# A change to a kernel

A Trainium2 kernel in Tile. Each change is traced through the code before it is run; then its result is given, and at the end why.

## The inputs

From the reference program:

~~~python
kernel_name = 'mk_cond_seq_d4_seqx_r8_4514a8'
~~~

The reference program's inputs, by name, type and shape:

~~~text
x: float32 [32, 128, 144]
cond_1152: float32 [32, 144]
L0_cond_w_mod: float32 [144, 864]
L0_cond_b_mod: float32 [864]
L0_cond_w_qkv: float32 [144, 432]
L0_cond_b_qkv: float32 [432]
L0_cond_g_q: float32 [9]
L0_cond_g_k: float32 [9]
L0_cond_w_proj: float32 [144, 144]
L0_cond_b_proj: float32 [144]
L0_cond_w1: float32 [144, 576]
L0_cond_b1: float32 [576]
L0_cond_w2: float32 [576, 144]
L0_cond_b2: float32 [144]
L1_cond_P: float32 [144, 64]
L1_cond_W: float32 [2016, 144]
L1_cond_b: float32 [2016]
L2_cond_W_qkv: float32 [144, 432]
L2_cond_b_qkv: float32 [432]
L2_cond_W_proj: float32 [144, 144]
L2_cond_b_proj: float32 [144]
L2_cond_W_fc1: float32 [144, 576]
L2_cond_b_fc1: float32 [576]
L2_cond_W_fc2: float32 [576, 144]
L2_cond_b_fc2: float32 [144]
L2_cond_W_ada: float32 [144, 864]
L2_cond_b_ada: float32 [864]
L3_cond_w_adaln: float32 [144, 864]
L3_cond_b_adaln: float32 [864]
L3_cond_w_qkv: float32 [144, 432]
L3_cond_b_qkv: float32 [432]
L3_cond_w_proj: float32 [144, 144]
L3_cond_b_proj: float32 [144]
L3_cond_w_gate: float32 [144, 4]
L3_cond_w1: float32 [4, 144, 576]
L3_cond_b1: float32 [4, 576]
L3_cond_w2: float32 [4, 576, 144]
L3_cond_b2: float32 [4, 144]
~~~

## The kernel

This version passes the check below. Parts that the changes do not touch are left out, as marked.

~~~python
from collections import defaultdict
from contextlib import ExitStack
import concourse.bass as bass
import concourse.tile as tile
from concourse import mybir
from concourse._compat import with_exitstack
F32 = mybir.dt.float32
U32 = mybir.dt.uint32
I32 = mybir.dt.int32
AF = mybir.ActivationFunctionType
ALU = mybir.AluOpType
AX = mybir.AxisListType
PSUM = bass.MemoryType.PSUM
DRAM = bass.MemoryType.DRAM
B, T, C = 32, 128, 144
KH = C // 2
CM, CR = 128, 16
NH, HD = 16, 9
FF = 4 * C
NFC = 5
# ... lines 21 to 31 stand in the diff
NSQ = 18
NSQ1 = 4
KP = 80
NB2 = B // 2
SH_A, SH_M, SC_A, SC_M = range(4)
MODC = 4 * (CM + 32)
SLOT = 16
ONE = HD
RSQRT = 0x5F3759DF
TINY = 2.0**-60
MASKED = 2.0**90
ROWS = (0, 2, 1, 3)
K_ID, K_MASK, K_TRI, K_UNIT, K_SU, K_I2, K_SGN = 0, 128, 130, 194, 258, 402, 546
K_THR = K_SGN + D
K_WTS = K_THR + 2 * NSQ
K_ONES = K_WTS + 2 * NSQ
K_END = K_ONES + D
@with_exitstack
def tile_kernel(ctx: ExitStack, tc: tile.TileContext, a: dict, out: bass.AP):
    nc = tc.nc
    ctx.enter_context(tc.manual_schedule())
    const = ctx.enter_context(tc.tile_pool(name="const", bufs=1))
    small = ctx.enter_context(tc.tile_pool(name="small", bufs=4))
    work = ctx.enter_context(tc.tile_pool(name="work", bufs=2))
    dram = ctx.enter_context(tc.tile_pool(name="dram", bufs=1, space=DRAM))
    ps_o = ctx.enter_context(tc.tile_pool(name="ps_o", bufs=1, space=PSUM))
    ps_m = ctx.enter_context(tc.tile_pool(name="ps_m", bufs=7, space=PSUM))
    def bank(shape, name):
        n = 1
        for s in shape[1:]:
            n *= s
        t = ps_m.tile([128, 512], F32, tag="m", name=name)
        v = t[: shape[0], :n]
        if len(shape) == 3:
            v = v.rearrange("p (a b) -> p a b", b=shape[2])
        elif len(shape) == 4:
            v = v.rearrange("p (a b c) -> p a b c", b=shape[2], c=shape[3])
        return v
    cst = const.tile([128, K_END], F32, name="cst")
    ident = cst[:, K_ID : K_ID + 128]
    rmask = cst[:, K_MASK : K_MASK + 2]
    x_sb = const.tile([128, B, C], F32, name="x_sb")
    def load_x(g):
        nc.sync.dma_start(
            x_sb[:, g * G : (g + 1) * G, :],
            a["x"][g * G : (g + 1) * G].rearrange("b t c -> t b c"),
        )
    def load(pool, name, q=None):
        t = pool.tile(list(a[name].shape), F32, name=name)
        (q or nc.sync).dma_start(t, a[name])
# ... lines 82 to 87 stand in the diff
    pe = prep.enter_context(tc.tile_pool(name="prep_expm", bufs=1))
    pw34 = pe.tile([128, 2, NB2, D], F32, name="pow34")
    def mat(name, tag=None):
        tag = tag or name
        if tag in ("pow1", "pow2"):
            at0 = MLP_COLS + 1024 * (tag == "pow2")
            return mlps[:, at0 : at0 + 1024].rearrange("p (b d) -> p b d", d=D)
        if tag in ("pow3", "pow4"):
            return pw34[:, int(tag == "pow4")]
        if tag in ("hi", "even_lo"):
            at0 = 4 + 2 * (tag == "hi")
            t = hid[:, at0 : at0 + 2].rearrange("p a i t -> p (a i t)")
            return t.rearrange("p (b d) -> p b d", d=D)
        return pe.tile([128, NB2, D], F32, tag=tag, name=name)
    def load_wmod(l, tags):
        w = []
        for k, tag in enumerate(tags):
            t = mat(f"{l}_wmod{k}", tag).rearrange("p b d -> p (b d)")[:KP, : MODC + 2 * C]
            nc.sync.dma_start(t, a[f"{l}_wmod"][:, k, :])
            w.append(t)
        return w
    cond = pp.tile([B, C], F32, name="cond")
    at = pp.tile([128, C + D], F32, name="at")
    nc.sync.dma_start(cond, a["cond"])
    nc.scalar.dma_start(cst[:, :K_UNIT], a["consts"][:, :K_UNIT])
    nc.scalar.dma_start(at[:, C:], a["consts"][:, K_UNIT:K_SU])
    nc.gpsimd.memset(at[D:, :C], 0.0)
# ... lines 115 to 127 left out
    def views(t, n1, n2):
        p = Block()
        p.w1, p.w1R = t[:, : n1 * 128], t[:, n1 * 128 : n1 * 256]
        p.w2 = t[:, n1 * 256 : n1 * 256 + n2 * C].rearrange("p (m c) -> p m c", c=C)
        return p
# ... lines 133 to 155 left out
    half = const.tile([128, 1], F32, name="half")
    nc.vector.memset(half, 0.5)
    before = const.tile([128, E, E], F32, name="before")
# ... lines 159 to 163 left out
    def ring(shape, name, n, fill):
        bufs = []
# ... lines 166 to 170 left out
        def take():
# ... lines 172 to 174 left out
    def zeros(t):
        nc.gpsimd.memset(t, 0.0)
    def fill_v(t):
        nc.gpsimd.memset(t, 0.0)
        tv = t.rearrange("p (q r) s -> p q r s", r=2)
# ... lines 180 to 199 left out
    def rows4(i):
        return slice(32 * i, 32 * i + 32)
    gates = dram.tile([3, 2, B * C], F32, name="gates")
    modM, modR = [], []
    def modulations(n):
# ... lines 205 to 207 left out
        ps = bank([128, 8, B], f"ps_mod{n}")
        for c in range(8):
            at0 = (c % 4) * (CM + 32)
            for r in range(1 if c < 4 else 4):
                m, at1 = (CM, at0) if c < 4 else (32, at0 + CM)
                for k in range(2):
                    rows = slice(0, KH + k)
# ... lines 215 to 224 left out
    def layer_gates(n):
        w = w_mods[n]
        psg = bank([B, 2, C], f"ps_gate{n}")
        for c in range(2):
            for k in range(2):
                rows = slice(0, KH + k)
# ... lines 231 to 240 left out
    def load_gates(layer, g, n):
        t = work.tile([128, G, C], F32, tag=f"gates{n}", name=f"gates_{layer}_{g}_{n}")
        nc.sync.dma_start(
            t.rearrange("p b c -> p (b c)"),
            gates[layer, n, g * G * C : (g + 1) * G * C].partition_broadcast(128),
        )
        return t
# ... lines 248 to 252 left out
    def prep_qr():
        ala = pq.tile([128, D], F32, name="ala")
        tri = cst[:, K_TRI : K_TRI + D]
        for j in range(D):
# ... lines 257 to 262 left out
            row = small.tile([128, C + 1], F32, tag="qrr", name=f"qrr{j}", bufs=2)
            s = small.tile([128, 8], F32, tag="qr", name=f"qr{j}")
            d, n2, nrm, den, rec = (s[:, i : i + 1] for i in range(5))
# ... lines 266 to 301 left out
        ps = bank([D, D], "ps_yr")
# ... lines 303 to 306 left out
        ps = bank([128, C + 1], "ps_uT")
        for h in range(2):
            rows = slice(h * D, (h + 1) * D)
# ... lines 310 to 319 left out
        ps = bank([128, 2, D], "ps_u")
# ... lines 321 to 324 left out
    def prep_expm():
# ... lines 326 to 335 left out
        for t in range(2):
            ps = bank([128, 512], f"ps_a{t}")
            for k in range(2):
                rows = slice(0, KH + k)
# ... lines 340 to 367 left out
        nc.vector.tensor_reduce(rs_, am, AX.X, ALU.add, apply_absolute_value=True)
        yield
        ps = bank([NB2, 2, D], "ps_norm")
# ... lines 371 to 398 left out
        ps = bank([128, NB2, NSQ + 1], "ps_vals")
        ones = cst[:NB2, K_ONES : K_ONES + D]
# ... lines 401 to 404 left out
        more = pe.tile([1, 1], mybir.dt.int32, name="more")
# ... lines 406 to 510 left out
    st = defaultdict(dict)
    gr = defaultdict(dict)
    def of(s):
        layer, b = divmod(s, B)
        return layer, b, (layer, b // G), b % G
# ... lines 516 to 520 left out
            bs = small.tile([128, 6], F32, tag="st", name=f"st_{kind}_{s}")
# ... lines 522 to 540 left out
        layer, b, g, i = of(s)
# ... lines 542 to 546 left out
        sh, sc = (SH_A, SC_A) if kind == "a" else (SH_M, SC_M)
        ps = bank([128, 2, T], f"ps_hT_{kind}_{s}")
# ... lines 549 to 561 left out
    def by_token(g, kind, i0, n, w, wR, name, rest_first=False):
# ... lines 563 to 572 left out
        ps = bank([128, n, w.shape[1]], f"{name}_{i0}")
# ... lines 574 to 615 left out
    def qk0_project(s):
        layer, b, g, i = of(s)
        ps = by_token0(g, i, 1, L0.wqk, L0.wqkR, f"ps_qk_{g[1]}")[:, 0, :]
        raw = work.tile(QS, F32, tag="qkraw", name=f"qkraw_{s}")
        sq = work.tile(QS, F32, tag="qksq", name=f"qksq_{s}", bufs=1)
# ... lines 621 to 649 left out
    def qk0_T(s):
        layer, b, g, i = of(s)
# ... lines 652 to 654 left out
        ps = bank([128, 4, T], f"ps_qkT_{s}")
# ... lines 656 to 662 left out
    def values(g, i0, n, rest_first=False):
        p = PARAMS[g[0]]
        if g[0] == 0:
            ps = by_token0(g, i0, n, p.wv, p.wvR, f"ps_v_{g[1]}")
            pss, copy = [ps.rearrange("p b c -> p (b c)")], nc.scalar.copy
        else:
            pss = yield from by_token(g, "a", i0, n, p.wv, p.wvR, f"ps_v_{g[0]}_{g[1]}", rest_first)
            copy = nc.vector.tensor_copy
        pair = take_v()
# ... lines 672 to 674 left out
        for i, ps in enumerate(pss):
            v = pair[:, 2 * m * i : 2 * m * (i + 1), :].rearrange("p (q r) s -> p q (r s)", r=2)
            src = ps.rearrange("p (q r d) -> p q r d", r=2, d=HD)
# ... lines 678 to 682 left out
    def largest(s):
        layer, b, g, i = of(s)
# ... lines 685 to 690 left out
    def scores(s, w, n):
        mm = ([], [])
        if s is not None:
            layer, b, g, i = of(s)
# ... lines 695 to 699 left out
            for t in range(2):
                for e in range(2):
                    rows = rows4(2 * n + e)
                    o = ps[e].rearrange("p (r t k) -> p r t k", r=2, t=2)[:, :, t, :]
                    mm[0].append((o, qT[rows, t, cols], kT[rows, :, t, cols]))
        if w is not None:
            layer, b, g, i = of(w)
# ... lines 707 to 709 left out
            for k in range(4):
                for e in range(2):
                    rows = rows4(2 * (1 - n) + e)
                    mm[1].append((pw[e][:, k * T : (k + 1) * T], kT[rows, k, cols], q2[rows, k % 2, :]))
        order = []
# ... lines 715 to 718 left out
        if s is not None:
            nmv = st[s]["nm"].rearrange("p (q s) -> p q s", s=SLOT)
            for e, view in enumerate(ps):
                at0 = 4 * n + 2 * e
# ... lines 723 to 747 left out
        on = work.tile([128, 2, T], F32, tag="on", name=f"on_{s}")
        nc.scalar.copy(on, po)
        st[s]["on"] = on
    def sums(s):
        po = st[s]["ot"][:, : 2 * T].rearrange("p (t q) -> p t q", t=2)
        for t in range(2):
            nc.tensor.transpose(po[:, t, :], st[s]["on"][:, t, :], ident)
        den = po.rearrange("p t (s c) -> p t s c", c=SLOT)[:, :, :, ONE]
# ... lines 756 to 761 left out
        on = st[s].pop("on").rearrange("p t q -> p (t q)")
# ... lines 763 to 779 left out
        nc.vector.tensor_tensor(oT, st[s].pop("on"), po, ALU.mult)
        st[s]["oT"] = oT
    sums_later = []
    def residual(b, ps, gate, name, later=False):
        def add():
            nc.gpsimd.tensor_tensor(x_sb[:, b, :], x_sb[:, b, :], t, ALU.add)
# ... lines 786 to 791 left out
    def project_out(s):
        layer, b, g, i = of(s)
        oT, w = st[s].pop("oT"), PARAMS[layer].wproj
        ps = bank([128, C], f"ps_pj_{s}")
# ... lines 796 to 798 left out
    def fc1(g, p, name, m, to, rest_first):
        hM, hR = gr[g]["hM_m"], gr[g]["hR_m"]
        pss = [bank([128, G, T], f"ps_h_{name}_{m + i}") for i in range(len(to))]
        cols = [slice(128 * (m + i), 128 * (m + i) + 128) for i in range(len(to))]
        tiles = [rows4((m + i) % 3) for i in range(len(to))]
        yield from both(
            [(ps, p.w1[:, c], hM) for ps, c in zip(pss, cols)],
            [(ps, p.w1R[r, c], hR[r]) for ps, c, r in zip(pss, cols, tiles)],
            rest_first,
        )
        t = small.tile([128, 1], F32, tag="gelu", name=f"gelu_{name}_{m}", bufs=1)
        nc.scalar.activation(t, half, AF.Gelu_apprx_tanh)
        for ps, i in zip(pss, to):
            n = 64 if g[0] < 2 and i == SHARED else 128
            nc.scalar.activation(hid[:n, i], ps[:n], AF.Gelu_apprx_tanh)
    def fc2(g, w2, i, first, name):
        ps = bank([128, C], f"ps_f_{name}")
        for m in range(NFC):
            at0 = first + m if m < NFC - 1 else SHARED
# ... lines 818 to 823 left out
        ps = fc2(g, MLPS[g[0]].w2, i, 0, f"{g[0]}_{b}")
        residual(b, ps, gr[g]["gm"][:, i, :], f"m_{g[0]}_{b}")
    def rotate_T(n):
        xM = work.tile([128, G, T], F32, tag="xM", name=f"xM_{n}", bufs=1)
        xR = work.tile([128, G, T], F32, tag="xR", name=f"xR_{n}", bufs=1)
        ps = bank([128, G, T], f"ps_xT_{n}")
        for i in range(G):
            nc.tensor.transpose(ps[:, i, :], x_sb[:, n * G + i, :CM], ident)
        nc.scalar.copy(xM, ps)
        ps = bank([128, G, T], f"ps_xR_{n}")
        for i in range(G):
            xr = take_xr()
            nc.gpsimd.tensor_copy(xr[:, :CR], x_sb[:, n * G + i, CM:])
            nc.tensor.transpose(ps[:, i, :], xr, ident)
        nc.scalar.copy(xR, ps)
        gr["rot", n] = xM, xR
    def rotate_in(n):
        xM, xR = gr.pop(("rot", n))
        ps = bank([128, 2, T], f"ps_z_{n}")
        for u, x in ((uM, xM), (uR, xR)):
            for h in range(2):
                nc.tensor.matmul(
                    ps[h * D : (h + 1) * D], u, x[:, 2 * h : 2 * h + 2, :],
                    start=u is uM, stop=u is uR,
                )
        zT = work.tile([128, 8, T], F32, tag="pr", name=f"zT_{n}", bufs=4)[:, :2, :]
        nc.scalar.copy(zT, ps)
        gr["rot", n] = zT
    def rotate(n):
        zT = gr.pop(("rot", n))
        for i in (0, 2, 1, 3):
            b, rows = n * G + i, slice(i // 2 * D, i // 2 * D + D)
            ps = bank([128, C], f"ps_d_{b}")
            nc.tensor.matmul(
# ... lines 858 to 863 stand in the diff
        ps = bank([128, T], f"ps_g_{g[1]}")
        for w, h in ((L3.wgate, hM), (L3.wgateR, hR)):
            for i in range(G):
                nc.tensor.matmul(ps[rows4(i)], w, h[:, i, :], start=h is hM, stop=h is hR)
        lgT = late.tile([128, T], F32, tag="lgT", name=f"lgT_{g[1]}")
        nc.scalar.copy(lgT, ps)
        yield
        ps = bank([128, 128], f"ps_gT_{g[1]}")
        nc.tensor.transpose(ps, lgT, ident)
        nc.vector.tensor_copy(lg, ps.rearrange("p (i e) -> p i e", i=G)[:, :, :E])
    def expert_ranks(g):
# ... lines 875 to 881 stand in the diff
        eq = small.tile(sh4, F32, tag="eq", name=f"eq_{g[1]}", bufs=2)
        other = lg.unsqueeze(2).to_broadcast(sh4)
        own = lg.unsqueeze(3).to_broadcast(sh4)
        nc.vector.tensor_tensor(gt, other, own, ALU.is_gt)
        nc.vector.tensor_tensor(eq, other, own, ALU.is_equal)
# ... lines 887 to 960 stand in the diff
        PARAMS[1] = load_attn(late, "L2", q)
        load_mlp("L2", MLP_COLS)
# ... lines 963 to 983 stand in the diff
    def without_means():
        nc.vector.tensor_scalar(g2, gqk[:, 0:1], gqk[:, 1:2], None, ALU.mult)
        wm = pp.tile([128, 32], F32, name="wm")
        for w in (L0.wqk, L0.wqkR):
            wh = w.rearrange("p (s d) -> p s d", d=HD)
            nc.vector.tensor_reduce(wm, wh, AX.X, ALU.add)
            nc.vector.tensor_scalar(wm, wm, 1.0 / HD, None, ALU.mult)
            nc.vector.tensor_tensor(wh, wh, wm.unsqueeze(2).to_broadcast([128, 32, HD]), ALU.subtract)
    def first_gates():
        layer_gates(0)
        w_mods.append(load_wmod("L3", ("pow1", "pow2")))
    prep_last = None
    rot_T = []
    def prepare_qr(tick, gap):
        nonlocal prep_qr, prep_last, qr_rest
        if late is not None:
            return
        if qr_rest:
            if tick < 0:
                pieces = {"e": 1, "stats": 2}
            else:
                pieces = {"a": 1, "t": 2, "den": 1, "y1": 1, "y2": 1}
            for _ in range(pieces.get(gap, 0)):
                next(prep_qr)
                qr_rest -= 1
        elif prep_qr:
            if next(prep_qr, 0) == 0:
# ... lines 1011 to 1023 left out
    GAP = 3
    first = (0, B + GAP, 2 * B + GAP)
    at_tick = {first[l] + b: l * B + b for l in range(3) for b in range(B)}
    gaps = defaultdict(list)
    stats = defaultdict(list)
    def put(tick, gap, f, *args):
        gaps[tick, gap].append((f, args))
    def put2(tick, gap, to, f, *args):
        halves = []
        def first_half():
            halves.append(f(*args))
            next(halves[0])
        def second_half():
            for _ in halves[0]:
                pass
        put(tick, gap, first_half)
        put(tick, to, second_half)
    for layer in range(3):
        ahead = 5 if layer == 0 else 6
        for n in range(NG):
            g = (layer, n)
            t0 = first[layer] + n * G
# ... lines 1046 to 1076 left out
            if layer == 0:
                for i in (0, 2):
                    put(t0 + i // 2, "b", lambda g=g, i=i: list(values(g, i, 2)))
            elif layer == 1:
                put2(t0, "stats", "b", values, g, 0, 2, True)
                put2(t0 + 1, "stats", "b", values, g, 2, 2, True)
            else:
                put2(t0, "y2", "y2", values, g, 0, 2, True)
                put2(t0 + 1, "den", "pre1", values, g, 2, 2)
            if layer:
                put2(t0 - 2, "c", "c", qk_chunks, g)
                if g == (1, 0):
                    put(t0 - 2, "y2", qk_masked, g)
                for r in (1, 0):
                    if layer == 2 and n > 2:
                        for t in range(2):
                            put(t0 - 2 + (r == 0), "z", qk_mask, g, nc.gpsimd, t, r)
                    elif g != (1, 0):
                        put(t0 - 1, "a", qk_mask, g, nc.gpsimd, 0, r)
                        put(t0 - 1, "b0", qk_mask, g, nc.scalar, 1, r)
            if layer == 0:
                put2(t0 + 10, "stats", "b", mlp1, g, 0, (0, 1, 2), True)
                put2(t0 + 11, "d", "d", mlp1, g, 3, (3, SHARED), False)
                for i in range(G):
                    put(t0 + 12 + i // 2, "bd"[i % 2], mlp2, g, i)
            elif layer == 1:
                put2(t0 + 8, "c", "c", mlp1, g, 0, (0, 1, 2), True)
                put2(t0 + 9, "c", "c", mlp1, g, 3, (3, SHARED), True)
# ... lines 1105 to 1133 stand in the diff
            prepare_qr(tick, gap)
            prepare_expm(tick, gap)
        if gap == ("t" if tick < 0 else "e" if tick < first[1] else "stats") and tick in stats:
            ln_stats(stats.pop(tick))
        for f, args in gaps.pop((tick, gap), ()):
# ... lines 1139 to 1152 stand in the diff
        fill(tick, "e")
        fill(tick, "t")
        scores(s0, s1, 0)
        fill(tick, "stats")
        if s2 is not None:
            weigh(s2)
        fill(tick, "b0")
        fill(tick, "b")
        fill(tick, "den")
        joined = tick >= first[1]
        if s2 is not None and not joined:
            sums(s2)
        fill(tick, "pre1")
        if s2 is not None and joined:
            sums_by_blocks(s2)
        scores(s0, s1, 1)
        fill(tick, "c")
        if s2 is not None and not joined:
            divide_T(s2)
        fill(tick, "y1")
        if s2 is not None and not joined:
            divide(s2)
        fill(tick, "y2")
        fill(tick, "y3")
        if not joined:
            fill(tick, "d")
        if s0 is not None:
# ... lines 1180 to 1217 left out
def kernel(**inputs):
# ... lines 1219 to 1221 left out
    inputs = {k: np.asarray(v) for k, v in inputs.items()}
    arrays = {"x": inputs["x"], "cond": inputs["cond_1152"]}
# ... lines 1224 to 1233 left out
    def main_and_rest(name, w, b, n):
        arrays[name] = np.ascontiguousarray(w[:CM])
        rest = np.zeros((4, 32, w.shape[1]), w.dtype)
# ... lines 1237 to 1239 left out
    for name, (wqkv, bqkv, wproj, bproj) in _ATTN.items():
        w, b = inputs[wqkv], inputs[bqkv]
        src = (HD * h[:, None] + d).ravel()
        if name == "L0":
            to = (HD * (8 * ht + 2 * hj + hr)[:, None] + d).ravel()
            n = C
        else:
            to = ((128 * ht + 32 * hj + SLOT * hr)[:, None] + d).ravel()
            n = 256
        wqk, bqk = np.zeros((C, 2 * n), w.dtype), np.zeros(2 * n, w.dtype)
        for i in range(2):
            wqk[:, i * n + to] = w[:, i * C + src]
            bqk[i * n + to] = b[i * C + src]
        if name != "L0":
            bqk[n + 128 * ht + 32 * hj + SLOT * hr + ONE + ht] = 1.0
        main_and_rest(f"{name}_wqk", wqk, bqk, 1 if name == "L0" else 4)
        main_and_rest(f"{name}_wv", w[:, 2 * C :], b[2 * C :], 1 if name == "L0" else 4)
        wp = np.zeros((128, 2, C), w.dtype)
        wp[((32 * hj + SLOT * hr)[:, None] + d).ravel(), np.repeat(ht, HD)] = inputs[wproj][src]
        wp[ONE, 0] = inputs[bproj]
        arrays[f"{name}_wproj"] = wp
    def mlp(name, w1, b1, w2):
        rest = np.zeros((128, w1.shape[1]), w1.dtype)
        for m in range(w1.shape[1] // 128):
            k, cols = m % 3, slice(128 * m, 128 * m + 128)
            rest[32 * k : 32 * k + CR, cols] = w1[CM:, cols]
            rest[32 * k + CR, cols] = b1[cols]
        w2 = w2.reshape(-1, 128, C).transpose(1, 0, 2).reshape(128, -1)
        arrays[f"{name}_mlp"] = np.hstack([w1[:CM], rest, w2])
    for l, ks in (("L0", ("w1", "b1", "w2", "b2")), ("L2", ("W_fc1", "b_fc1", "W_fc2", "b_fc2"))):
        w1, b1, w2, b2 = (inputs[f"{l}_cond_{k}"] for k in ks)
# ... lines 1271 to 1286 stand in the diff
    for name, (wn, bn) in _MOD.items():
        w, b = inputs[wn], inputs[bn]
        wm, bm = np.zeros((C, MODC + 2 * C), w.dtype), np.zeros(MODC + 2 * C, w.dtype)
        for i, chunk in enumerate((0, 3, 1, 4)):
            to, src = i * (CM + 32), slice(chunk * C, (chunk + 1) * C)
            wm[:, to : to + C], bm[to : to + C] = w[:, src], b[src]
            if i < 2:
                bm[to + C] = 1.0
            else:
                bm[to + C : to + CM + 32] = -1.0
        for i, chunk in enumerate((2, 5)):
            to, src = MODC + i * C, slice(chunk * C, (chunk + 1) * C)
            wm[:, to : to + C], bm[to : to + C] = w[:, src], b[src]
        arrays[f"{name}_wmod"] = halves(wm, bm)
    g = np.zeros((128, 2), inputs["L0_cond_g_q"].dtype)
    for i, k in enumerate(("L0_cond_g_q", "L0_cond_g_k")):
        g.reshape(8, SLOT, 2)[:, :HD, i] = inputs[k]
    arrays["g"] = g
    W, bias = inputs["L1_cond_W"], inputs["L1_cond_b"]
    iu, ju = np.triu_indices(D, k=1)
    w4 = np.zeros((KP, 2, D, D), W.dtype)
    cols = W.T.reshape(2, KH, -1).transpose(1, 0, 2)
    for i, j in ((iu, ju), (ju, iu)):
        w4[:KH, :, i, j] = cols
        w4[KH, 1, i, j] = bias
    arrays["W4"] = w4
# ... lines 1313 to 1323 left out
~~~

## The check

Each version is built for the chip and then run in the instruction-level simulator with its race detector on. The run must end, and the outputs must be finite and agree with the reference within bounds. A version can fail by a data race, a semaphore race, a deadlock, NaN or inf, wrong values, a read of memory that it has not written, or a refusal by the build. The simulator fills memory that was never written with NaN and refuses most reads of bytes that still belong to an earlier tile. Tile gives a tile its slot at its first write; tiles of one tag take their slots in the order in which the code first writes them, while other ready work may be reordered; a deadlock over slots is found when the kernel is built.

## Change 1, to the kernel above

~~~diff
--- before.py
+++ after.py
@@ -21,11 +21,13 @@
 SHARED = 8
 NPC = 9
 MLP_COLS = NFC * (128 + 128 + C)
-PAIR_COLS = NPC * (256 + C)
 D = 64
 E = 4
 G = 4
 NG = B // G
+SETS = ((0,), (1,), (2, 3), (4, 5), (6, 7))
+EXP2_COLS = 4 * C
+DUMP = 4096
 EPS = 1e-6
 SCALE = HD**-0.5
 THETA = 2.0
@@ -82,6 +84,7 @@
         return t
     mlps = const.tile([128, MLP_COLS + 2048], F32, name="mlps")
     hid = const.tile([128, NPC, G, T], F32, name="hid")
+    hid_flat = hid.rearrange("p m i t -> p (m i t)")
     prep = ExitStack()
     pp = prep.enter_context(tc.tile_pool(name="prep", bufs=1))
     pq = prep.enter_context(tc.tile_pool(name="prep_qr", bufs=1))
@@ -858,6 +861,40 @@
                 ps, zT[rows, i % 2, :], rotU[rows, 2 * n + i % 2, :], start=True, stop=True
             )
             nc.vector.tensor_tensor(x_sb[:, b, :], x_sb[:, b, :], ps, ALU.add)
+    set_of = {n: (k, i) for k, ns in enumerate(SETS) for i, n in enumerate(ns)}
+    class Experts:
+        pass
+    sets = []
+    row_bufs = [hid_flat[:, 2304 + 256 * i : 2560 + 256 * i] for i in range(3)]
+    xg_bufs = [hid_flat[:, 3072 + 256 * i : 3328 + 256 * i] for i in range(6)]
+    h_bufs = [hid_flat[:, 1152 * i : 1152 * i + 1152] for i in range(2)]
+    def expert_constants():
+        K = Experts()
+        t = load(late, "sorting", nc.sync)
+        K.iota, K.lower, K.slot = t[:, :128], t[:, 128:256], t[:, 256:275]
+        K.row = t[:, 275:291].rearrange("p (b k) -> p b k", k=2)
+        K.cw = late.tile([128, G, 32], F32, name="cw_rows")
+        nc.gpsimd.memset(K.cw, 0.0)
+        for k, ns in enumerate(SETS):
+            S = Experts()
+            S.nb = G * len(ns)
+            S.nt = 2 * S.nb + 3
+            S.x = dram.tile([S.nb * T, 256], F32, name=f"expert_x{k}")
+            S.y = dram.tile([DUMP + 2048, C], F32, name=f"expert_y{k}")
+            gen = places(k)
+            S.steps = lambda gen=gen: next(gen, None)
+            sets.append(S)
+        return K
+    def token_rows(s):
+        layer, b, g, i = of(s)
+        k, j = set_of[g[1]]
+        ps = bank([128, 2, 128], f"ps_row_{s}")
+        nc.tensor.transpose(ps[:, 0, :], gr[g]["hM_m"][:, i, :], ident)
+        nc.tensor.transpose(ps[:, 1, :], gr[g]["hR_m"][:, i, :], ident)
+        row = row_bufs[b % 3]
+        nc.vector.tensor_copy(row, ps.rearrange("p a c -> p (a c)"))
+        at0 = (j * G + i) * T
+        nc.sync.dma_start(sets[k].x[at0 : at0 + T], row)
     def gate_logits(g):
         gr[g]["lg"] = lg = small.tile([128, G, E], F32, tag="lg", name=f"lg_{g[1]}", bufs=2)
         hM, hR = gr[g]["hM_m"], gr[g]["hR_m"]
@@ -875,7 +912,14 @@
         lg = gr[g]["lg"]
         sh = [128, G, E]
         sh4 = [128, G, E, E]
-        cw = small.tile(sh, F32, tag="cw", name=f"cw_{g[1]}", bufs=2)
+        k, j = set_of[g[1]]
+        S, at0 = sets[k], j * G
+        if j == 0:
+            S.sel = small.tile([128, 9, E], F32, tag="sel", name=f"sel_{k}", bufs=2)
+            S.one = small.tile([128, 8, 2, E], F32, tag="one_k", name=f"one_k_{k}", bufs=2)
+            S.w = small.tile([128, 8, 2], F32, tag="w_k", name=f"w_k_{k}", bufs=3)
+            nc.vector.memset(S.sel[:, S.nb], 0.0)
+        cw = small.tile([128, G, E], F32, tag="cw", name=f"cw_{g[1]}", bufs=6)
         rank = small.tile(sh, F32, tag="rank", name=f"rank_{g[1]}", bufs=2)
         one = small.tile([128, G, 1], F32, tag="one", name=f"one_{g[1]}", bufs=2)
         gt = small.tile(sh4, F32, tag="gt", name=f"gt_{g[1]}", bufs=2)
@@ -887,74 +931,284 @@
         nc.vector.tensor_tensor(eq, eq, before.unsqueeze(1).to_broadcast(sh4), ALU.mult)
         nc.vector.tensor_tensor(gt, gt, eq, ALU.add)
         nc.vector.tensor_reduce(rank, gt, AX.X, ALU.add)
-        nc.vector.tensor_scalar(rank, rank, 1.5, None, ALU.is_lt)
+        nc.vector.tensor_tensor(
+            S.one[:, at0 : at0 + G], rank.unsqueeze(2).to_broadcast([128, G, 2, E]),
+            K.iota[:, :2].unsqueeze(1).unsqueeze(3).to_broadcast([128, G, 2, E]), ALU.is_equal,
+        )
+        rank = S.sel[:, at0 : at0 + G]
+        nc.vector.tensor_tensor(
+            rank, S.one[:, at0 : at0 + G, 0], S.one[:, at0 : at0 + G, 1], ALU.add
+        )
         nc.vector.tensor_reduce(one, lg, AX.X, ALU.max)
         nc.vector.tensor_tensor(lg, lg, one.to_broadcast(sh), ALU.subtract)
         gr[g]["cw"] = cw, rank, one
     def expert_weights(g):
         lg, (cw, rank, one) = gr[g].pop("lg"), gr[g]["cw"]
+        k, j = set_of[g[1]]
+        S, at0 = sets[k], j * G
         nc.scalar.activation(lg, lg, AF.Exp)
-        nc.vector.tensor_tensor(cw, lg, rank, ALU.mult)
-        nc.vector.tensor_reduce(one, cw, AX.X, ALU.add)
+        nc.vector.tensor_tensor(lg, lg, rank, ALU.mult)
+        nc.vector.tensor_reduce(one, lg, AX.X, ALU.add)
         nc.vector.reciprocal(one, one)
-        nc.vector.tensor_tensor(cw, cw, one.to_broadcast([128, G, E]), ALU.mult)
+        nc.vector.tensor_tensor(
+            cw, lg, one.to_broadcast([128, G, E]), ALU.mult
+        )
+        of_k = small.tile([128, G, 2, E], F32, tag="of_k", name=f"of_k_{g[1]}", bufs=1)
+        nc.vector.tensor_tensor(
+            of_k, S.one[:, at0 : at0 + G],
+            cw.unsqueeze(2).to_broadcast([128, G, 2, E]), ALU.mult,
+        )
+        nc.vector.tensor_reduce(S.w[:, at0 : at0 + G], of_k, AX.X, ALU.add)
         gr[g]["cw"] = cw
-    def moe_bias(g, i):
-        if i == 0:
-            gr[g]["acc"] = late.tile([128, G, C], F32, tag="acc", name=f"acc_{g[1]}", bufs=2)
-        acc = gr[g]["acc"][:, i, :]
-        for e in range(E):
-            w = gr[g]["cw"][:, i, e : e + 1]
-            t = acc
-            if e:
-                t = late.tile([128, C], F32, tag="bias", name=f"bias_{g[1]}_{i}_{e}", bufs=2)
-            nc.gpsimd.tensor_scalar(t, L3.b2[:, e, :], w, 0.0, ALU.mult, ALU.add)
-            if e:
-                nc.gpsimd.tensor_tensor(acc, acc, t, ALU.add)
-    def moe1(g, pair, part, rest_first):
-        to = ((0, 1, 2), (SHARED, 3, 4), (5, 6, 7))[part]
-        return fc1(g, PAIRS[pair], f"3_{g[1]}_{pair}", 3 * part, to, rest_first)
-    def shared_by_gate(g, pair):
-        cwx = late.tile([128, G, 2, 64], F32, tag="cwx", name=f"cwx_{g[1]}_{pair}", bufs=1)
-        cw = gr[g]["cw"][:, :, 2 * pair : 2 * pair + 2]
-        nc.gpsimd.tensor_copy(cwx, cw.unsqueeze(3).to_broadcast([128, G, 2, 64]))
+    def places(k):
+        S = sets[k]
+        nb, nt = S.nb, S.nt
+        ps = bank([128, 9, E], f"ps_pre_{k}")
+        nc.tensor.matmul(ps[:, : nb + 1], K.lower, S.sel[:, : nb + 1], start=True, stop=False)
+        ones = cst[:, K_ONES : K_ONES + 1].to_broadcast([128, 128])
+        for b in range(nb):
+            nc.tensor.matmul(
+                ps[:, b + 1 : nb + 1], ones,
+                S.sel[:, b : b + 1].to_broadcast([128, nb - b, E]), start=False, stop=b == nb - 1,
+            )
+        tb = small.tile([128, 3, E], F32, tag="tb", name=f"tb_{k}", bufs=1)
+        ni = small.tile([128, E], I32, tag="ni", name=f"ni_{k}", bufs=1)
+        ge = small.tile([128, E, E], F32, tag="ge", name=f"ge_{k}", bufs=1)
+        nc.vector.tensor_scalar(ni, ps[:, nb], 127.0, None, ALU.add)
+        nc.vector.tensor_scalar(ni, ni, 7, None, ALU.logical_shift_right)
+        nc.vector.tensor_copy(tb[:, 0], ni)
+        nc.vector.tensor_tensor(
+            ge, before, tb[:, 0].unsqueeze(1).to_broadcast([128, E, E]), ALU.mult
+        )
+        nc.vector.tensor_reduce(tb[:, 1], ge, AX.X, ALU.add)
+        pos = small.tile([128, 8, E], F32, tag="pos", name=f"pos_{k}", bufs=1)[:, :nb]
+        nc.vector.scalar_tensor_tensor(
+            pos, tb[:, 1].unsqueeze(1).to_broadcast([128, nb, E]), 128.0, ps[:, :nb],
+            ALU.mult, ALU.add,
+        )
+        at_k = small.tile([128, 8, 2, E], F32, tag="at_k", name=f"at_k_{k}", bufs=1)[:, :nb]
+        nc.vector.tensor_tensor(
+            at_k, S.one[:, :nb], pos.unsqueeze(2).to_broadcast([128, nb, 2, E]), ALU.mult
+        )
+        pk = small.tile([128, 16], F32, tag="pk", name=f"pk_{k}", bufs=1)[:, : 2 * nb]
+        nc.vector.tensor_reduce(pk, at_k.rearrange("p b k e -> p (b k) e"), AX.X, ALU.add)
+        pi = small.tile([128, 3, 16], I32, tag="pi", name=f"pi_{k}", bufs=1)[:, :, : 2 * nb]
+        nc.vector.tensor_copy(pi[:, 2], pk)
+        nc.vector.tensor_scalar(pi[:, 0], pi[:, 2], 7, None, ALU.logical_shift_right)
+        nc.vector.tensor_scalar(pi[:, 1], pi[:, 2], 127, None, ALU.bitwise_and)
+        hilo = small.tile([128, 2, 16], F32, tag="hilo", name=f"hilo_{k}", bufs=1)[:, :, : 2 * nb]
+        nc.vector.tensor_copy(hilo, pi[:, :2])
         yield
-        ps = bank([128, G, T], f"ps_cw_{g[1]}_{pair}")
-        for i in range(G):
-            nc.tensor.transpose(ps[:, i, :], cwx[:, i, :, :].rearrange("p e c -> p (e c)"), ident)
-        nc.vector.tensor_tensor(hid[:, SHARED], hid[:, SHARED], ps, ALU.mult)
-    def moe2(g, e, i):
-        for _ in moe2_parts(g, e, i):
-            pass
-    def moe2_parts(g, e, i):
-        acc, w2, at0 = gr[g]["acc"][:, i, :], PAIRS[e // 2].w2, 4 * (e % 2)
-        ps = bank([128, 2, C], f"ps_f_3_{g[1]}_{e}_{i}")
-        for m in range(4):
+        tv = work.tile([128, 16, 19], F32, tag="qksq", name=f"tv_{k}", bufs=1)[:, : 2 * nb, :nt]
+        sh = [128, 2 * nb, nt]
+        nc.vector.tensor_tensor(
+            tv, K.iota[:, :nt].unsqueeze(1).to_broadcast(sh),
+            hilo[:, 0].unsqueeze(2).to_broadcast(sh), ALU.is_equal,
+        )
+        nc.vector.tensor_tensor(
+            tv, tv, K.row[:, :nb].rearrange("p b k -> p (b k)").unsqueeze(2).to_broadcast(sh),
+            ALU.mult,
+        )
+        late_than = small.tile([1, 19, E - 1], F32, tag="lt", name=f"lt_{k}", bufs=1)[:, :nt]
+        nc.vector.tensor_tensor(
+            late_than, K.iota[:1, :nt].unsqueeze(2).to_broadcast([1, nt, E - 1]),
+            tb[:1, 1, 1:].unsqueeze(1).to_broadcast([1, nt, E - 1]), ALU.is_ge,
+        )
+        ex = small.tile([1, 19], F32, tag="ex", name=f"ex_{k}", bufs=1)[:, :nt]
+        nc.vector.tensor_reduce(ex, late_than, AX.X, ALU.add)
+        S.expert = small.tile([1, 19], I32, tag="expert", name=f"expert_{k}", bufs=2)
+        nc.vector.tensor_copy(S.expert[:, :nt], ex)
+        yield
+        ids = small.tile([128, 19], F32, tag="ids", name=f"ids_{k}", bufs=1)[:, :nt]
+        for q in range(nb // 2):
+            hot = work.tile([128, 4, 128], F32, tag=("xM", "xR")[q % 2], name=f"hot_{k}_{q}", bufs=1)
+            ps = bank([128, 19], f"ps_slots_{k}_{q}")[:, :nt]
+            for i in range(4):
+                at0 = 4 * q + i
+                nc.vector.tensor_scalar(
+                    hot[:, i], K.iota, hilo[:, 1, at0 : at0 + 1], None, ALU.is_equal
+                )
+            for i in range(4):
+                nc.tensor.matmul(ps, hot[:, i], tv[:, 4 * q + i], start=i == 0, stop=i == 3)
+            if q == 0:
+                nc.vector.tensor_copy(ids, ps)
+            else:
+                nc.vector.tensor_tensor(ids, ids, ps, ALU.add)
+            yield
+        S.take = small.tile([128, 19], I32, tag="take", name=f"take_{k}", bufs=2)
+        S.give = small.tile([128, 19], I32, tag="give", name=f"give_{k}", bufs=2)
+        empty = small.tile([128, 19], F32, tag="empty", name=f"empty_{k}", bufs=1)
+        nc.vector.scalar_tensor_tensor(
+            empty[:, :nt], ids, DUMP - 0.5, K.slot[:, :nt], ALU.is_lt, ALU.mult
+        )
+        nc.vector.tensor_copy(S.take[:, :nt], ids)
+        nc.vector.tensor_tensor(S.give[:, :nt], ids, empty[:, :nt], ALU.add)
+        nc.vector.tensor_scalar(S.take[:, :nt], S.take[:, :nt], 1023, None, ALU.bitwise_and)
+        yield
+    def tiles_of(k, j):
+        return range(2 * j, min(2 * j + 2, sets[k].nt))
+    n_taken = {"x": 0, "h": 0, "w": 0}
+    def fetch(k, t):
+        S = sets[k]
+        S.xg = getattr(S, "xg", {})
+        S.xg[t] = xg_bufs[n_taken["x"] % 6]
+        n_taken["x"] += 1
+        nc.gpsimd.indirect_dma_start(
+            S.xg[t], None, S.x[:, :],
+            bass.IndirectOffsetOnAxis(ap=S.take[:, t : t + 1].bitcast(U32), axis=0),
+        )
+    def fetch_w(k, j):
+        S = sets[k]
+        S.w1 = getattr(S, "w1", {})
+        n = n_taken["w"]
+        n_taken["w"] += 1
+        slot = mlps[:, 3 * FF * (n % 2) : 3 * FF * (n % 2 + 1)]
+        half_ = mlps[:, 6 * FF + C * (n % 3) : 6 * FF + C * (n % 3 + 1)]
+        S.w1[j] = slot, half_
+        for u, t in enumerate(tiles_of(k, j)):
+            e = nc.values_load(
+                S.expert[:, t : t + 1], engines=(mybir.EngineType.SP,), min_val=0, max_val=E - 1
+            )
+            rows = slice(64 * u, 64 * u + 64)
+            nc.sync.dma_start(
+                slot[:, FF * u : FF * u + FF], a["L3_w1"][bass.ds(e * 128, 128), :]
+            )
+            nc.sync.dma_start(
+                slot[rows4(u), 2 * FF : 3 * FF], a["L3_w1R"][bass.ds(e * 32, 32), :]
+            )
+            nc.sync.dma_start(half_[rows], a["L3_w2h"][bass.ds(e * 64, 64), :])
+    def turned(k, j):
+        S = sets[k]
+        n = len(tiles_of(k, j))
+        ps = bank([128, 4, 128], f"ps_X_{k}_{j}")
+        for u, t in enumerate(tiles_of(k, j)):
+            x = S.xg.pop(t)
+            nc.tensor.transpose(ps[:, 2 * u], x[:, :128], ident)
+            nc.tensor.transpose(ps[:, 2 * u + 1], x[:, 128:], ident)
+        S.xT = late.tile([128, 4, 128], F32, tag="xT", name=f"xT_{k}_{j}", bufs=1)
+        nc.scalar.copy(S.xT[:, : 2 * n], ps[:, : 2 * n])
+    def expert1(k, j):
+        S, xT = sets[k], sets[k].xT
+        ts = list(enumerate(tiles_of(k, j)))
+        slot, half_ = S.w1.pop(j)
+        psa = [bank([128, 4, 128], f"ps_H_{k}_{t}") for u, t in ts]
+        psc = bank([128, 128], f"ps_Hc_{k}_{j}")
+        for u, t in ts:
+            for m in range(4):
+                at0 = FF * u + 128 * m
+                nc.tensor.matmul(
+                    psa[u][:, m], slot[:, at0 : at0 + 128], xT[:, 2 * u], start=m == 0, stop=False
+                )
+        for u, t in ts:
+            at0 = FF * u + 512
             nc.tensor.matmul(
-                ps[:, 0, :], hid[:, at0 + m, i, :], w2[:, at0 + m, :], start=m == 0, stop=m == 3
-            )
-        yield
-        if e % 2 == 0:
-            nc.tensor.matmul(
-                ps[:, 1, :], hid[:, SHARED, i, :], w2[:, SHARED, :], start=True, stop=True
-            )
-        w = gr[g]["cw"][:, i, e : e + 1]
-        nc.vector.scalar_tensor_tensor(acc, ps[:, 0, :], w, acc, ALU.mult, ALU.add)
-        if e % 2 == 0:
-            nc.vector.tensor_tensor(acc, acc, ps[:, 1, :], ALU.add)
-    def moe_out(g):
-        acc, n = gr[g]["acc"], g[1]
-        xg = x_sb[:, n * G : (n + 1) * G, :]
-        nc.gpsimd.tensor_tensor(acc, acc, gr[g]["gm"], ALU.mult)
-        nc.gpsimd.tensor_tensor(xg, xg, acc, ALU.add)
-        nc.sync.dma_start(out[n * G : (n + 1) * G].rearrange("b t c -> t b c"), xg)
+                psc[64 * u : 64 * u + 64], slot[:, at0 : at0 + 64], xT[:, 2 * u],
+                start=True, stop=False,
+            )
+        for m in range(5):
+            at0 = 2 * FF + 128 * m
+            for u, t in ts:
+                rows = rows4(u)
+                o, n = (psa[u][:, m], 128) if m < 4 else (psc[64 * u : 64 * u + 64], 64)
+                nc.tensor.matmul(
+                    o, slot[rows, at0 : at0 + n], xT[rows, 2 * u + 1], start=False, stop=m >= 3
+                )
+        t = small.tile([128, 1], F32, tag="gelu", name=f"gelu_3_{k}_{j}", bufs=1)
+        nc.scalar.activation(t, half, AF.Gelu_apprx_tanh)
+        H = S.H = h_bufs[n_taken["h"] % 2]
+        n_taken["h"] += 1
+        for u, t in ts:
+            nc.scalar.activation(
+                H[:, 512 * u : 512 * u + 512], psa[u].rearrange("p m t -> p (m t)"),
+                AF.Gelu_apprx_tanh,
+            )
+        n = 64 * len(ts)
+        nc.scalar.activation(H[:n, 1024:1152], psc[:n], AF.Gelu_apprx_tanh)
+        S.job = k, j, half_, H, ts
+    def expert2(job):
+        k, j, half_, H, ts = job
+        S = sets[k]
+        at = [
+            nc.values_load(
+                S.expert[:, t : t + 1], engines=(mybir.EngineType.PE,), min_val=0,
+                max_val=E - 1,
+            ) * EXP2_COLS
+            for u, t in ts
+        ]
+        ps = [bank([128, C], f"ps_Y_{k}_{t}") for u, t in ts]
+        def w(at0, u):
+            return exp_w2[:, at0 : at0 + (E - 1) * EXP2_COLS + C][:, bass.ds(at[u], C)]
+        for u, t in ts:
+            for m in range(4):
+                at0 = 512 * u + 128 * m
+                nc.tensor.matmul(
+                    ps[u], H[:, at0 : at0 + 128], w(C * m, u), start=m == 0, stop=False
+                )
+        for u, t in ts:
+            rows = slice(64 * u, 64 * u + 64)
+            nc.tensor.matmul(ps[u], H[rows, 1024:1152], half_[rows], start=False, stop=True)
+        y = late.tile([128, 2, C], F32, tag="ys", name=f"ys_{k}_{j}", bufs=3)
+        for u, t in ts:
+            nc.vector.tensor_copy(y[:, u], ps[u])
+        for u, t in ts:
+            to_give.append((k, t, y, u))
+    to_give = []
+    def give():
+        if not to_give:
+            return
+        k, t, y, u = to_give.pop(0)
+        S = sets[k]
+        nc.gpsimd.indirect_dma_start(
+            S.y[:, :], bass.IndirectOffsetOnAxis(ap=S.give[:, t : t + 1].bitcast(U32), axis=0),
+            y[:, u], None,
+        )
+    def fetch_y(s):
+        layer, b, g, i = of(s)
+        k, j = set_of[g[1]]
+        at0 = DUMP + (j * G + i) * T
+        y = work.tile([128, 2, C], F32, tag="qkraw", name=f"y_{s}")
+        nc.sync.dma_start(
+            y, sets[k].y[at0 : at0 + 2048].rearrange("(q t) c -> t q c", t=T)[:, 0:16:8]
+            if False else sets[k].y[DUMP : DUMP + 2048].rearrange("(q t) c -> t q c", t=T)[
+                :, j * G + i : j * G + i + 9 : 8
+            ],
+        )
+        st[s]["y"] = y
+    def gate_bias(g):
+        cw = K.cw
+        nc.gpsimd.tensor_copy(cw[:, :, :E], gr[g].pop("cw"))
+        ps = bank([128, 128], f"ps_cwT_{g[1]}")
+        nc.tensor.transpose(ps, cw.rearrange("p i e -> p (i e)"), ident)
+        t = late.tile([128, 128], F32, tag="cwT", name=f"cwT_{g[1]}")
+        nc.scalar.copy(t, ps)
+        gr[g]["cwT"] = t
+    def combine(g, i0):
+        cwT, n = gr[g]["cwT"], g[1]
+        k, j = set_of[n]
+        S = sets[k]
+        ps = bank([128, 2, C], f"ps_b2_{n}_{i0}")
+        for i in range(2):
+            rows = slice(32 * (i0 + i), 32 * (i0 + i) + E)
+            nc.tensor.matmul(ps[:, i], cwT[rows], b2[rows], start=True, stop=True)
+        for i in range(2):
+            s = 2 * B + n * G + i0 + i
+            b, at0 = n * G + i0 + i, j * G + i0 + i
+            y = st[s].pop("y")
+            acc = y[:, 0]
+            nc.vector.scalar_tensor_tensor(
+                acc, acc, S.w[:, at0, 0:1], ps[:, i], ALU.mult, ALU.add
+            )
+            nc.vector.scalar_tensor_tensor(
+                acc, y[:, 1], S.w[:, at0, 1:2], acc, ALU.mult, ALU.add
+            )
+            nc.gpsimd.tensor_tensor(acc, acc, gr[g]["gm"][:, i0 + i, :], ALU.mult)
+            nc.gpsimd.tensor_tensor(x_sb[:, b, :], x_sb[:, b, :], acc, ALU.add)
+        b = n * G + i0
+        nc.sync.dma_start(out[b : b + 2].rearrange("b t c -> t b c"), x_sb[:, b : b + 2, :])
     late = L3 = None
-    PAIRS = []
-    def load_pair(n, t):
-        nc.sync.dma_start(t, a[f"L3_{n}_mlp"])
-        PAIRS.append(views(t, NPC, NPC))
+    exp_w2 = K = b2 = None
     def load_late():
-        nonlocal late, L3
+        nonlocal late, L3, exp_w2, K, b2
         prep.close()
         late = ctx.enter_context(tc.tile_pool(name="late", bufs=1))
         q = nc.sync
@@ -963,21 +1217,22 @@
         PARAMS[2] = L3 = Block()
         for k in ("wgate", "wgateR"):
             setattr(L3, k, load(late, f"L3_{k}", q))
-        load_pair(0, late.tile([128, PAIR_COLS], F32, name="pair0"))
+        exp_w2 = late.tile([128, E * EXP2_COLS], F32, name="exp_w2")
+        q.dma_start(exp_w2, a["L3_w2"])
+        b2 = late.tile([128, C], F32, name="b2")
+        q.dma_start(b2, a["L3_b2"])
+        K = expert_constants()
     def load_L3():
         t, at0 = rotU.rearrange("p b c -> p (b c)"), 0
-        for k in ("wqk", "wqkR", "wv", "wvR", "wproj", "b2"):
+        for k in ("wqk", "wqkR", "wv", "wvR", "wproj"):
             src = a[f"L3_{k}"]
-            shape = [128, E, C] if k == "b2" else list(src.shape)
+            shape = list(src.shape)
             n = shape[1] * (shape[2] if len(shape) == 3 else 1)
             v = t[:, at0 : at0 + n]
             at0 += n
-            if k == "b2":
-                nc.sync.dma_start(v, src.partition_broadcast(128))
             if len(shape) == 3:
                 v = v.rearrange("p (m c) -> p m c", c=shape[2])
-            if k != "b2":
-                nc.sync.dma_start(v, src)
+            nc.sync.dma_start(v, src)
             setattr(L3, k, v)
     prep_qr, prep_expm = prep_qr(), prep_expm()
     g2 = const.tile([128, 1], F32, name="g2")
@@ -1105,29 +1360,85 @@
                 for i in range(G):
                     put(t0 + (10, 10, 11, 11)[i], "bdbc"[i], mlp2, g, i)
             else:
+                for i in range(G):
+                    put(t0 + i + 4, "den", token_rows, 2 * B + n * G + i)
                 put2(t0 + 7, "den", "c", gate_logits, g)
                 put(t0 + 8, "e", expert_ranks, g)
                 put(t0 + 8, "stats", expert_weights, g)
-                for i in range(G):
-                    put(t0 + 8 + i // 2, "cdab"[i], moe_bias, g, i)
-                for pair in range(2):
-                    at_ = t0 + 8 + 2 * pair
-                    put2(at_, "stats", "b0", moe1, g, pair, 0, True)
-                    put2(at_, "den", "pre1", moe1, g, pair, 1, False)
-                    put2(at_ + 1, "stats", "b0", moe1, g, pair, 2, True)
-                    put2(at_, "stats", "y1", shared_by_gate, g, pair)
-                    put2(at_, "y2", "y3", moe2_parts, g, 2 * pair, 0)
-                    put(at_ + 1, "b", moe2, g, 2 * pair, 1)
-                    put(at_ + 1, "c", moe2, g, 2 * pair, 2)
-                    put(at_ + 1, "y2", moe2, g, 2 * pair, 3)
-                    for i in range(G):
-                        put(at_ + 2, "aabb"[i], moe2, g, 2 * pair + 1, i)
-                put(t0 + 12, "b", moe_out, g)
+    units = []
+    for k, ns in enumerate(SETS):
+        ready = first[2] + G * ns[-1] + 8
+        end = first[2] + G * SETS[k + 1][-1] + 10 if k + 1 < len(SETS) else None
+        nt = 2 * G * len(ns) + 3
+        pairs = (nt + 1) // 2
+        units.append((ready, end, nt, pairs))
     put(-5, "b", modulations, 0)
     put(-4, "b", first_gates)
     put(-4, "z", without_means)
     put(first[1] + B - 10, "c", load_L3)
-    put(first[1] + B + 7, "d", lambda: load_pair(1, mlps[:, :PAIR_COLS]))
+    SLOTS = ("b0", "pre1", "y2")
+    need_gm = defaultdict(list)
+    def slot_of(q):
+        return q // len(SLOTS), SLOTS[q % len(SLOTS)]
+    def put_sets():
+        pairs_ = [(k, j) for k, u in enumerate(units) for j in range(u[3])]
+        order, when = [], {}
+        for J, (k, j) in enumerate(pairs_):
+            order += [("f", J)] + [("s", J - 1)] * (j > 0)
+            if j == units[k][3] - 1:
+                order.append(("s", J))
+        q = 0
+        for k, (ready, end, nt, pairs) in enumerate(units):
+            for gap in ("b0", "pre1") + ("c", "y2") * (G * len(SETS[k]) // 4) + ("z",):
+                put(ready, gap, lambda k=k: sets[k].steps())
+            mine = [u for u in order if pairs_[u[1]][0] == k]
+            q0 = max(q, len(SLOTS) * (ready + 2))
+            room = None if end is None else len(SLOTS) * end - q0
+            for i, u in enumerate(mine):
+                q = when[u] = q0 + (i if room is None else i * room // len(mine))
+            q += 1
+        for a, b in zip(order, order[1:]):
+            assert when[a] <= when[b], (a, b, when[a], when[b])
+        def fetches(J, q):
+            k, j = pairs_[J]
+            q = max(q, len(SLOTS) * (units[k][0] + 1) + 1)
+            assert q < when["f", J], (J, q, when["f", J])
+            for t in range(2 * j, min(2 * j + 2, units[k][2])):
+                put(*slot_of(q), fetch, k, t)
+            put(*slot_of(q), fetch_w, k, j)
+        jobs = {}
+        def first_product(J):
+            expert1(*pairs_[J])
+            jobs[J] = sets[pairs_[J][0]].job
+        for J in range(3):
+            fetches(J, 0)
+        for n, u in enumerate(order):
+            J, at_ = u[1], when[u]
+            k, j = pairs_[J]
+            if u[0] == "f":
+                if J == 0:
+                    put(*slot_of(at_ - 1), turned, k, j)
+                put(*slot_of(at_), first_product, J)
+                if J + 1 < len(pairs_):
+                    put(*slot_of(max(at_, when["f", J + 1] - 1)), turned, *pairs_[J + 1])
+            else:
+                put(*slot_of(at_), lambda J=J: expert2(jobs.pop(J)))
+                for i in range(1, 3):
+                    put(*slot_of(at_ + i), give)
+                if J + 3 < len(pairs_):
+                    fetches(J + 3, at_)
+                if j == units[k][3] - 1:
+                    done = at_ // len(SLOTS) + 2
+                    for i, nn in enumerate(SETS[k]):
+                        g = 2, nn
+                        put(done + i, "den", gate_bias, g)
+                        for i0 in (0, 2):
+                            for ii in range(2):
+                                put(done + i, ("b", "y1")[i0 // 2], fetch_y, 2 * B + nn * G + i0 + ii)
+                            put(done + i, ("c", "z")[i0 // 2], combine, g, i0)
+                        need_gm[done + i - 1].append(nn)
+        return done + 2
+    last_tick = put_sets()
     def fill(tick, gap):
         prepare_qr(tick, gap)
         while (tick, gap) == (last_prep, "b0") and late is None:
@@ -1139,14 +1450,16 @@
             f(*args)
         prepare_expm(tick, gap)
     last_prep = first[1] - 5
-    for tick in range(-6, first[2] + B + 14):
+    for tick in range(-6, last_tick):
         s0, s1, s2 = (at_tick.get(tick - k) for k in range(3))
         for layer in range(3):
             for n in range(NG):
                 if tick == first[layer] + n * G:
                     gr[layer, n]["ga"] = load_gates(layer, n, 0)
-                if tick == first[layer] + n * G + (6 if layer else 9):
+                if layer < 2 and tick == first[layer] + n * G + (6 if layer else 9):
                     gr[layer, n]["gm"] = load_gates(layer, n, 1)
+        for n in need_gm.get(tick, ()):
+            gr[2, n]["gm"] = load_gates(2, n, 1)
         while sums_later:
             sums_later.pop()()
         fill(tick, "a")
@@ -1271,16 +1584,22 @@
         pad = np.zeros((C + 1, 64), w1.dtype)
         w2 = np.vstack([w2, b2, pad[:63, :1].repeat(C, 1)])
         mlp(l, np.hstack([w1, pad[:C]]), np.hstack([b1, pad[C]]), w2)
-    for n in range(2):
-        w1, b1, w2 = ([inputs[f"L3_cond_{k}"][2 * n + i] for i in range(2)] for k in ("w1", "b1", "w2"))
-        w1, b1 = (
-            np.concatenate([x[0][..., :384], x[0][..., 512:], x[1][..., 512:], x[0][..., 384:512],
-                            x[1][..., :512]], axis=-1)
-            for x in (w1, b1)
-        )
-        w2 = np.vstack([w2[0][:512], w2[1][:512], w2[0][512:], w2[1][512:]])
-        mlp(f"L3_{n}", w1, b1, w2)
-    arrays["L3_b2"] = inputs["L3_cond_b2"].ravel()
+    w1, b1, w2, bias = (inputs[f"L3_cond_{k}"] for k in ("w1", "b1", "w2", "b2"))
+    rest = np.zeros((E, 32, FF), w1.dtype)
+    rest[:, :CR], rest[:, CR] = w1[:, CM:], b1
+    arrays["L3_w1"] = w1[:, :CM].reshape(E * 128, FF)
+    arrays["L3_w1R"] = rest.reshape(E * 32, FF)
+    arrays["L3_w2"] = w2[:, :512].reshape(E, 4, 128, C).transpose(2, 0, 1, 3).reshape(128, -1)
+    arrays["L3_w2h"] = w2[:, 512:].reshape(E * 64, C)
+    b2 = np.zeros((128, C), w1.dtype)
+    for e in range(E):
+        b2[e::32] = bias[e]
+    arrays["L3_b2"] = b2
+    p = np.arange(128)
+    arrays["sorting"] = np.hstack([
+        np.tile(p, (128, 1)), p[:, None] < p, p[:, None] + 128 * p[:19],
+        (DUMP + p[:, None, None] + 128 * p[:8, None] + 1024 * p[:2]).reshape(128, -1),
+    ]).astype(w1.dtype)
     w = inputs["L3_cond_w_gate"]
     w = np.pad(w, ((0, 0), (0, 32 - E)))
     main_and_rest("L3_wgate", w, np.zeros(32, w.dtype), 1)
~~~

### Trace

1. Hunks in order.
 - Constants: `PAIR_COLS` goes; `SETS`, `EXP2_COLS` = 576 and `DUMP` = 4096 come.
 - `hid_flat`: a view of `hid`, 9*4*128 = 4608 columns.
 - New functions: `expert_constants`, `token_rows`, `places`, `fetch`, `fetch_w`, `turned`, `expert1`, `expert2`, `give`, `fetch_y`, `gate_bias`, `combine`. They touch `hid_flat`, `mlps`, DRAM tiles `S.x`/`S.y`, tag "m" banks, and tags "qksq", "qkraw", "xM", "xR".
 - `expert_ranks` and `expert_weights` fill `S.sel`, `S.one`, `S.w`.
 - `load_late`/`load_L3`: pair weights out; `exp_w2`, `b2`, `sorting` in.
 - Schedule: `units`, `put_sets`, `need_gm`, a new last tick.
 - Host: `L3_w1`, `L3_w1R`, `L3_w2`, `L3_w2h`, `L3_b2`, `sorting`.

2. Sorting arithmetic. `K.lower[p,m] = p<m` gives the rank inside a block. The `ones` matmuls add block b's counts to columns b+1..nb, and `ps[:, nb]` is the total because `S.sel[:, S.nb]` is zeroed. One `start=True` covers columns 0..nb, and later matmuls accumulate on set bits. Tiles needed: floor((256*nb + 4*127)/128) = 2nb+3, equal to `S.nt`. Row ids are 4096+1024k+128b+p; `& 1023` gives 128b+p, inside `S.x` (nb*128 rows). Empty slots have id 0, and `empty` redirects their `give` to p+128t, at most 2431, below 4096. This is consistent.

3. Does `places` get all its turns? It has nb/2+3 segments. For nb=4 the puts are b0, pre1, c, y2, z: 5. For nb=8: 2+4+1 = 7. Both match.

4. Buffers over `hid`. `h_bufs` take 0..2303, `row_bufs` 2304..3071, `xg_bufs` 3072..4607. Layer 1 uses `hid` 0..3 and 8, last at tick first[1]+28+11 = 74. Row buffers lie in planes 4 and 5, which layer 1 does not use, and the first `fetch` is at tick 76. No overlap arises. In `mlps`, weights take 2*1728 = 3456 plus 3*144 = 3888, of 4048 columns, and layer 1's use also ends at tick 74.

5. Schedule numbers. first[2] = 67. Set 0: ready 75, end 81, nt 11, 6 pairs. q0 = 3*77 = 231, room 12, 12 units: f0 231, f1 232, s0 233, f2 234, s1 235, f3 236, s2 237, f4 238, s3 239, f5 240, s4 241, s5 242. Set 1: q0 = 243, so f6 = 243. The monotonic asserts hold for these.

6. How many first-layer weight sets are live? `slot = mlps[:, 3 * FF * (n % 2) : ...]` has two slots; `half_` has three.
 The prologue is `for J in range(3): fetches(J, 0)`. Inside, q = max(0, 3*(75+1)+1) = 229 for all three, which is tick 76, gap "pre1". There `fetch_w` runs for J=0 (n=0, slot 0), J=1 (n=1, slot 1), J=2 (n=2, slot 0 again).
 `expert1` for J=0 runs at q 231, tick 77, after all three in program order, and pops slot 0. Tile's dependencies order that read after the last earlier write, which is J=2's DMA. So tiles 0 and 1 are multiplied by the weights fetched for tiles 4 and 5.

7. Could those weights be the same? Set 0 has 1024 assignments over 4 experts; tile 0 belongs to the lowest expert with tokens. Tiles 4 and 5 share its expert only if it fills more than four tiles, over 512 assignments. A token picks an expert once at most, so an expert has at most 512 assignments, or 4 tiles. Tiles 4 and 5 therefore never belong to expert 0 when it is nonempty, and `S.expert` differs. The weights are wrong with certainty for tile 0.

8. Is steady state sound? J+3 is fetched at s_J, after f_{J+1} in the order, and shares parity with J+1, so that slot is free. At a set boundary the order is f5, s4, s5, f6. `fetches(8, 242)` for set 1 has q = max(242, 3*80+1 = 241) = 242, and n=8 uses slot 0, which n=6 filled at 241. f6 at 243 has not read it. The same overwrite thus recurs at the start of the next set.

9. `half_` with three slots: J+3 is put after `expert2(J)`, so its old contents are read first. `xg_bufs` has six slots for three pairs; `turned` for J precedes s_J. Both close.

10. `expert1` banks: `psa[u]` has one `start` per bank at m=0, and other columns overwrite on clear bits. `psc` halves lie in different quadrants, each with its own `start`. The accumulation is right.

11. `combine`: two matmuls from rows 32*i0 and 32*(i0+1) write all 128 partitions of one bank, `ps[:, 0]` and `ps[:, 1]`. The Trainium skill's PSUM page says that writes from different row tiles of one tiling mode into one bank and quadrant collide on the chip, where queue order does not separate them. Is this caught first? It is a real hazard; whether the simulator models row-tile concurrency is not settled by any printed line. It stays as the rival.

12. `fetch_y`: the slice b : b+9 : 8 gives q = b and b+8, matching 1024k+128b+p. Gives fall at slots at_+1 and at_+2, while `done` = at_//3+2 is later: for 242, gives are in tick 81 and the reads in tick 82. All read rows are written.

13. `exp_w2` view: at0 up to 432, plus 3*576+144, gives 2304, in range. Whether hM columns are ready one per tick for `token_rows` lies in omitted lines.

14. Weighing. The overwrite of weight slot 0 before its read is certain on every schedule, ordered by Tile and finite, so no race or NaN need show; the outputs of the affected tiles go through the wrong expert. The possible bank conflict in `combine` ranks second. The forecast is wrong values.

Verdict before the run: it gives wrong values (chance of passing: 5 in 100).

### Result

The version failed with a data race.

~~~text
PsumBankConflict: PSUM bank conflict (core 0): PE WRITE(ps_b2_0_0_15907) and the earlier PE WRITE(ps_b2_0_0_15907) both use PSUM bank 5, partitions 0-31, and nothing orders them: the earlier instruction is PE instruction #5992 and engine PE is only synchronized with PE instructions through #5977. PSUM collision: two Tensor Engine matmuls from different row tiles (stationary operands at SBUF partitions 0 and 32, tiling mode 32x128) write the same PSUM bank quadrant (partitions 0-127 and 0-127) without ordering. The PE array runs different row tiles of one tiling mode concurrently; on trn2 this is NRT error 1004 (PSUM_COLLISION) at 4 or more fp32 columns per matmul and silently wrong sums at 1-2 columns.
Prior Instruction I-15908 :  PE Matmult wait:S[DVE_49]>=2047 out=[dt.float32@ps_b2_0_0_15907_set:[[512, 128], [1, 144]]] in=[dt.float32@b2_7887_set:[[144, 4], [1, 144]], dt.float32@cwT_0_15807_set:[[128, 4], [1, 128]]] start_tensor_calc=True stop_tensor_calc=True tile_size=(32, 128) tile_position=(0, 0) 
Current Instruction I-15909 :  PE Matmult out=[dt.float32@ps_b2_0_0_15907_set+144:[[512, 128], [1, 144]]] in=[dt.float32@b2_7887_set+4608:[[144, 4], [1, 144]], dt.float32@cwT_0_15807_set+4096:[[128, 4], [1, 128]]] start_tensor_calc=True stop_tensor_calc=True tile_size=(32, 128) tile_position=(32, 0)  update:S[PE_49]+=2
~~~

## Trying a fix

Step 11 named this: matmuls I-15908 and I-15909, row tiles 0 and 32, fill both halves of `ps_b2_0_0` in bank 5 unordered. One bank per block cures it. Steps 6 and 8 also hold: weight slots are refilled unread, so those fetches move behind `first_product`.

~~~diff
--- before.py
+++ after.py
@@ -1187,9 +1187,8 @@
         k, j = set_of[n]
         S = sets[k]
-        ps = bank([128, 2, C], f"ps_b2_{n}_{i0}")
         for i in range(2):
+            ps = bank([128, C], f"ps_b2_{n}_{i0 + i}")
             rows = slice(32 * (i0 + i), 32 * (i0 + i) + E)
-            nc.tensor.matmul(ps[:, i], cwT[rows], b2[rows], start=True, stop=True)
-        for i in range(2):
+            nc.tensor.matmul(ps, cwT[rows], b2[rows], start=True, stop=True)
             s = 2 * B + n * G + i0 + i
             b, at0 = n * G + i0 + i, j * G + i0 + i
@@ -1197,5 +1196,5 @@
             acc = y[:, 0]
             nc.vector.scalar_tensor_tensor(
-                acc, acc, S.w[:, at0, 0:1], ps[:, i], ALU.mult, ALU.add
+                acc, acc, S.w[:, at0, 0:1], ps, ALU.mult, ALU.add
             )
             nc.vector.scalar_tensor_tensor(
@@ -1411,5 +1410,5 @@
             expert1(*pairs_[J])
             jobs[J] = sets[pairs_[J][0]].job
-        for J in range(3):
+        for J in range(2):
             fetches(J, 0)
         for n, u in enumerate(order):
@@ -1420,4 +1419,6 @@
                     put(*slot_of(at_ - 1), turned, k, j)
                 put(*slot_of(at_), first_product, J)
+                if j == 0 and J + 2 < len(pairs_):
+                    fetches(J + 2, at_)
                 if J + 1 < len(pairs_):
                     put(*slot_of(max(at_, when["f", J + 1] - 1)), turned, *pairs_[J + 1])
@@ -1426,5 +1427,5 @@
                 for i in range(1, 3):
                     put(*slot_of(at_ + i), give)
-                if J + 3 < len(pairs_):
+                if j < units[k][3] - 1 and J + 3 < len(pairs_):
                     fetches(J + 3, at_)
                 if j == units[k][3] - 1:
~~~

Each bias matmul now has its own live bank, read before the next is written, so one bank stays open as before. The third pair of each set (2, 8, 14, 24, 34) is fetched right after the first pair's `first_product`, three to six slots before its own use, so the asserts hold and every pair is fetched once. The remaining risk is a further fault in the long tail that the conflict hid. Chance of passing: 77 in 100.

The patched version passed the check.

The run confirms that the hunks together pass; it was not run on a chip. The bank hunk cures the conflict. That each bank is read before the next is written is the order of the code only: where the two tiles lie in different banks, nothing makes the second matmul wait for that read, and both banks can be in use at once. The fetch hunks were not tested alone, so the wrong values of steps 6 and 8 rest on the code. For each set's third pair `fetch` of the rows moves later too, though `xg_bufs` had room and only `fetch_w` needed it.

## Why change 1 failed

The rule is the one the message and the Trainium skill's PSUM page give: different row tiles may not write one bank quadrant at the same time, and disjoint columns do not help. Before the change the bias was added by `moe_bias` on `nc.gpsimd`, with no matmul. The pair for `i0` = 2 has the same shape. A chip would be harmed: these matmuls write 144 fp32 columns each.

The trace in hindsight. Step 11 found the exact pair, then left it as "the rival" because no line settled whether the simulator models row tiles. The check's text named a race detector, and the skill page gives the collision as measured; the shared `ps` and its row slices were printed. Step 14 then ranked a finite value error first, although outputs are compared only after a run that ends without a race.

Steps 6 and 7 found a real second fault by the code. No run shows its wrong values by themselves; the patched version removes it together with the conflict.

Step 8's opening, that the steady state is sound, holds inside a set; its own boundary case is the same fault. Step 10 calls the accumulation right without weighing row tiles: the `rows4(u)` matmuls both write `psc`, and what keeps them apart is the different quadrants that the step names.

To carry over. When matmuls take their stationary operands from different row tiles of one tiling mode, check that no two write the same PSUM bank and quadrant, even in disjoint columns, unless something beyond queue order orders them. Rank such a race ahead of a wrong value, since the run stops on it before outputs are compared.
